# A change to a kernel

A Trainium2 kernel in Tile for eight cores. Each change is traced through the code before it is run; then its result is given, and at the end why.

## The inputs

From the reference program:

~~~python
kernel_name = 'mk_conv_preact_d2_conv_nchw256_746050'
~~~

The reference program's inputs, by name, type and shape, before any split over the cores:

~~~text
x: bfloat16 [8, 256, 128, 128]
L0_conv_Wp: bfloat16 [512, 256]
L0_conv_bp: bfloat16 [512]
L0_conv_Wm: bfloat16 [256, 256]
L0_conv_bm: bfloat16 [256]
L0_conv_alpha: bfloat16 [1]
L0_conv_beta: bfloat16 [1]
L1_conv_w1: bfloat16 [16, 256]
L1_conv_w2: bfloat16 [256, 16]
~~~

## The kernel

This version passes the check below.

~~~python
import numpy as np
from concourse import mybir
import concourse.bass as bass
from concourse.libnrt import get_dma_mask_from_physical, PhysicalAddress, logical_to_physical_core_id
BF = mybir.dt.bfloat16
F32 = mybir.dt.float32
ACTF = mybir.ActivationFunctionType
ALU = mybir.AluOpType
AX = mybir.AxisListType
NARM = 128
def input_shard_spec():
    return {"x": (None, None, ("core_a", "core_b"), "hbm")}
def _phys(arm, rank):
    tgt = arm.logical - arm.logical % 8 + rank
    return logical_to_physical_core_id(tgt, 0 if NARM == 128 else arm.logical // 128, trn_type="TRN2")
def _route(arm, rank):
    dst = logical_to_physical_core_id(arm.logical - arm.logical % 8 + rank, 0, trn_type="TRN2")
    pa = PhysicalAddress.from_phys(dst, node_id=arm.node_id_4)
    return pa, get_dma_mask_from_physical(arm.pa.phys, dst)
def _send(cc, arm, targets, src, sem):
    dsts = []
    for rank, ap in targets:
        pa, mask = _route(arm, rank)
        dsts.append(bass.Dst(ap, rid=pa.rid, pnc=pa.pnc, write_sem=sem.sem if hasattr(sem, "sem") else sem))
    cc.remote_dma_fused([bass.RemoteDMATransfer(dma_engine_mask=mask, src=src, dsts=dsts)])
def kernel(tc, ins, outs):
    from contextlib import ExitStack
    nc = tc.nc
    x, Wp, bp, Wm, bm = (ins[k] for k in ("x", "L0_conv_Wp", "L0_conv_bp", "L0_conv_Wm", "L0_conv_bm"))
    alpha, beta, w1, w2 = (ins[k] for k in ("L0_conv_alpha", "L0_conv_beta", "L1_conv_w1", "L1_conv_w2"))
    out = outs[0]
    NI = 8
    V, A, P, G = nc.vector, nc.scalar, nc.tensor, nc.gpsimd
    groups = [list(range(8))]
    pid = nc.sync.partition_id()
    is0 = nc.sync.snap(pid == 0)
    with ExitStack() as es:
        def pool(name, bufs):
            return es.enter_context(tc.sbuf_pool(name=name, bufs=bufs))
        def ppool(name, bufs):
            return es.enter_context(tc.psum_pool(name=name, bufs=bufs))
        const = pool("const", 1)
        xp = pool("xp", 5)
        ro_p = pool("ro", 2)
        yp_p = pool("yp", 2)
        sq_p = pool("sq", 2)
        bt_p = pool("bt", 7)
        oh_p = pool("oh", 5)
        land_p = pool("land", 3)
        w = pool("w", 2)
        w3 = pool("w3", 3)
        u = pool("u", 1)
        sm = pool("sm", 2)
        ps_sim = ppool("ps_sim", 2)
        ps_bt = ppool("ps_bt", 2)
        ps_mm = ppool("ps_mm", 2)
        ps_ag = ppool("ps_ag", 1)
        ps_s = ppool("ps_s", 1)
        early_ms = tc.manual_schedule()
        early_ms.__enter__()
        pv_ = nc.vector.partition_id()
        hb = nc.vector.snap(pv_ % 2)
        hg = nc.gpsimd.snap(nc.gpsimd.partition_id() % 2)
        nc.scalar.preload_act_table_set("natural_log_exp_and_others")
        eyeb_np = np.eye(128, dtype=np.float32)
        grp_np = np.kron(np.eye(16), np.ones((8, 8))).astype(np.float32)
        b32_np = np.kron(np.eye(4), np.ones((32, 32))).astype(np.float32)
        cmask_np = np.zeros((128, 2, 2), np.float32)
        for pch in range(128):
            cmask_np[pch, (pch // 32) // 2, (pch // 32) % 2] = 1
        par_np = np.zeros((128, 4), np.float32)
        par_np[0::2, 0] = 1
        par_np[1::2, 1] = 1
        par_np[:, 2:4] = -par_np[:, 0:2]
        ex_np = np.zeros((128, 128), np.float32)
        ex_np[0:16] = grp_np[0:128:8]
        cst = np.concatenate([eyeb_np, grp_np, b32_np, cmask_np.reshape(128, 4), par_np, ex_np], axis=1)
        cst_sb = const.tile([128, 520], F32, name="cst_sb")
        xt0 = xp.tile([128, 2, 2, 1024], BF, name="xt")
        for a in range(2):
            nc.sync.dma_start(out=xt0[:, :, a, :], in_=x[0, 128 * a:128 * a + 128].rearrange("p (k h) w -> p k (h w)", k=2))
        nc.sync.dma_start(out=cst_sb[:], in_=nc.inline_tensor(cst, name="cst_all")[:, :])
        idf = cst_sb[:, 0:128]
        grp = cst_sb[:, 128:256]
        cmask = cst_sb[:, 384:388].rearrange("p (a b) -> p a b", a=2)
        exp16 = cst_sb[0:16, 392:520]
        par = cst_sb[:, 388:392]
        dm = const.tile([128, 2], F32, name="dm")
        dg_np = np.zeros((8, 2), np.float32)
        for r in range(8):
            if r % 2 == r // 4:
                dg_np[r, (r // 2) % 2] = 1
        dgt = nc.inline_tensor(dg_np, name="dgt")
        stg = land_p.tile([128, 7, 1024], BF, name="land")
        wst = stg[:, 0, 0:1024].rearrange("p (g c) -> p g c", g=4)
        nc.scalar.dma_start(out=wst, in_=Wp.rearrange("(g p) c -> p g c", p=128))
        wmst = stg[:, 1, 0:512].rearrange("p (g c) -> p g c", g=2)
        nc.scalar.dma_start(out=wmst, in_=Wm.rearrange("(g p) c -> p g c", p=128))
        w1st = stg[0:16, 2, 0:256]
        nc.scalar.dma_start(out=w1st, in_=w1[:, :])
        w2st = stg[:, 3, 0:32].rearrange("p (g c) -> p g c", g=2)
        nc.scalar.dma_start(out=w2st, in_=w2.rearrange("(g p) c -> p g c", p=128))
        bpv_st = stg[:, 4, 0:512]
        nc.sync.dma_start(out=bpv_st, in_=bp.rearrange("(o d) -> o d", o=1).to_broadcast([128, 512]))
        ab_st = const.tile([128, 2], BF, name="ab_st")
        nc.sync.dma_start(out=ab_st[:, 0:1], in_=alpha.rearrange("(o f) -> o f", o=1).to_broadcast([128, 1]))
        nc.sync.dma_start(out=ab_st[:, 1:2], in_=beta.rearrange("(o f) -> o f", o=1).to_broadcast([128, 1]))
        bst = const.tile([128, 2], BF, name="bst")
        nc.sync.dma_start(out=bst[:], in_=bm.rearrange("(g p) -> p g", p=128))
        nc.sync.dma_start(out=dm[:], in_=dgt[bass.ds(pid, 1), :].to_broadcast([128, 2]))
        S = {}
        NPIX = 1.0 / (8 * 128 * 128)
        junk = const.tile([128, 2048], BF, name="junk")
        d0 = S[0] = {"xt": xt0}
        d0["own"] = w.tile([128, 64], F32, name="own")
        d0["st1"] = sm.tile([128, 4], F32, name="st1")
        for a in range(2):
            A.activation(junk[:].rearrange("p (k f) -> p k f", k=2), xt0[:, :, a, :], ACTF.Square, accum_out=d0["st1"][:, 2 + a:3 + a])
            for k in range(2):
                V.tensor_reduce(out=d0["own"][:, 32 * a + 16 * k:32 * a + 16 * k + 16].rearrange("p (g b) -> p g b", g=2),
                                in_=xt0[:, k, a, :].rearrange("p (g h b e) -> p g b h e", g=2, h=8, b=8), axis=AX.XY, op=ALU.add)
        V.tensor_reduce(out=d0["st1"][:, 0:2], in_=d0["own"][:].rearrange("p (a b) -> p a b", a=2), axis=AX.X, op=ALU.add)
        idb = const.tile([128, 128], BF, name="idb")
        V.tensor_copy(out=idb[:], in_=idf)
        b32 = const.tile([128, 128], BF, name="b32")
        V.tensor_copy(out=b32[:], in_=cst_sb[:, 256:384])
        bmc = const.tile([128, 2], F32, name="bmc")
        V.tensor_copy(out=bmc[:], in_=bst[:])
        bpp = const.tile([128, 2], F32, name="bpp")
        bpt = sq_p.tile([128, 2, 128], F32, name="bpt", tag="sq")
        V.tensor_tensor(out=bpt[:].rearrange("p g (f j) -> p g f j", f=4), in0=bpv_st.rearrange("p (g f t j) -> p t g f j", g=2, f=4, t=2)[:, 0],
                        in1=idf.rearrange("p (o f j) -> p o f j", o=1, f=4).to_broadcast([128, 2, 4, 32]), op=ALU.mult)
        V.tensor_reduce(out=bpp[:], in_=bpt[:], axis=AX.X, op=ALU.add)
        bpv = const.tile([128, 4, 32], F32, name="bpv")
        bpv5 = bpv_st.rearrange("p (g f t j) -> p g f t j", g=4, f=2, t=2)
        V.tensor_scalar(out=bpv[:], in0=bpv5[:, :, 0, 1, :], scalar1=par[:, 0:1], scalar2=None, op0=ALU.mult)
        V.scalar_tensor_tensor(out=bpv[:], in0=bpv5[:, :, 1, 1, :], scalar=par[:, 1:2], in1=bpv[:], op0=ALU.mult, op1=ALU.add)
        abf = const.tile([128, 2], F32, name="abf")
        V.tensor_copy(out=abf[:], in_=ab_st[:])
        WpT = const.tile([128, 2, 2, 8, 32], BF, name="WpT")
        for g in range(4):
            pt = ps_bt.tile([128, 4, 128], BF, name="bt_ps")
            for a in range(2):
                P.transpose(pt[:, a, :], wst[:, g, 128 * a:128 * a + 128], idb[:])
            for a in range(2):
                for t in range(2):
                    V.tensor_copy(out=WpT[:, a, t, 2 * g:2 * g + 2, :],
                                  in_=pt[:, a, :].rearrange("p (f t j) -> p t f j", f=2, t=2)[:, t])
        YV, CVS = [], []
        for i in range(5):
            t_ = const.tile([128, 2, 8, 33], BF, name=f"yv{i}")
            G.memset(t_[:, :, :, 32:33], 1.0)
            YV.append(t_)
        for i in range(2):
            t_ = const.tile([128, 4, 33], F32, name=f"cvs{i}")
            G.memset(t_[:, :, 32:33], 1.0)
            CVS.append(t_)
        Tbds = []
        for i in range(2):
            tb = const.tile([128, 4, 2, 32], BF, name=f"tbd{i}")
            G.memset(tb[:], 0.0)
            Tbds.append(tb)
        lnk = const.tile([128, 1], F32, name="lnk")
        V.memset(lnk[:], 10 * float(np.log(2.0)))
        def group_stats(mean, src4, r_):
            V.tensor_scalar(out=mean, in0=src4[:, 0:2], scalar1=NPIX, scalar2=None, op0=ALU.mult)
            t2 = sm.tile([128, 2], F32, name="gs_t2")
            V.scalar_tensor_tensor(out=t2[:], in0=mean, scalar=-1.0, in1=mean, op0=ALU.mult, op1=ALU.mult)
            V.scalar_tensor_tensor(out=t2[:], in0=src4[:, 2:4], scalar=NPIX, in1=t2[:], op0=ALU.mult, op1=ALU.add)
            V.tensor_scalar(out=t2[:], in0=t2[:], scalar1=0.0, scalar2=1e-5, op0=ALU.max, op1=ALU.add)
            A.activation(t2[:], t2[:], ACTF.Ln)
            A.activation(r_, t2[:], ACTF.Exp, scale=-0.5)
        WmT = w1T = w2T = None
        def consts2():
            nonlocal WmT, w1T, w2T
            WmT = const.tile([128, 2, 256], BF, name="WmT")
            for a in range(2):
                pt = ps_bt.tile([128, 4, 128], BF, name="bt_ps")
                for g in range(2):
                    P.transpose(pt[:, g, :], wmst[:, g, 128 * a:128 * a + 128], idb[:])
                V.tensor_copy(out=WmT[:, a, :], in_=pt[:, 0:2, :].rearrange("p g d -> p (g d)"))
            w1T = const.tile([128, 2, 16], F32, name="w1T")
            w2T = const.tile([16, 2, 128], F32, name="w2T")
            pt = ps_bt.tile([128, 4, 128], BF, name="bt_ps")
            for a in range(2):
                P.transpose(pt[:, a, 0:16], w1st[:, 128 * a:128 * a + 128], idb[0:16, 0:16])
                P.transpose(pt[0:16, 2 + a, :], w2st[:, a, :], idb[:])
            V.tensor_copy(out=w1T[:], in_=pt[:, 0:2, 0:16])
            V.tensor_copy(out=w2T[:], in_=pt[0:16, 2:4, :])
        ev = {}
        def at(slot, phase, fn, *args):
            ev.setdefault((slot, phase), []).append((fn, args))
        def load(n):
            d = S[n] = {}
            xt = d["xt"] = xp.tile([128, 2, 2, 1024], BF, name="xt")
            if n < 5:
                V.memset(xt[:, 0, :, 0:1], 0.0)
            for a in range(2):
                nc.sync.dma_start(out=xt[:, :, a, :], in_=x[n, 128 * a:128 * a + 128].rearrange("p (k h) w -> p k (h w)", k=2))
        def px(n, a, b, ln=512):
            o = b * ln
            return S[n]["xt"][:, o // 1024, a, o % 1024:o % 1024 + ln]
        def p_pool(n, a):
            d = S[n]
            xt = d["xt"]
            if a == 0:
                d["own"] = w.tile([128, 64], F32, name="own")
                d["st1"] = sm.tile([128, 4], F32, name="st1")
            t1 = d["t1", a] = sq_p.tile([128, 4, 256], F32, name="v1a", tag="sq")
            for k in range(2):
                xa = xt[:, k, a, :].rearrange("p (h f) -> p h f", h=2)
                G.tensor_tensor(out=t1[:, 2 * k:2 * k + 2], in0=xa[:, :, 0:256], in1=xa[:, :, 256:512], op=ALU.add)
            G.tensor_tensor(out=t1[:, :, 0:128], in0=t1[:, :, 0:128], in1=t1[:, :, 128:256], op=ALU.add)
            G.tensor_tensor(out=t1[:, :, 0:64], in0=t1[:, :, 0:64], in1=t1[:, :, 64:128], op=ALU.add)
        def p_sq(n, a):
            d = S[n]
            A.activation(junk[:].rearrange("p (k f) -> p k f", k=2), d["xt"][:, :, a, :], ACTF.Square, accum_out=d["st1"][:, 2 + a:3 + a])
        def p_red(n, a):
            d = S[n]
            V.tensor_reduce(out=d["own"][:, 32 * a:32 * a + 32].rearrange("p (g b) -> p g b", g=4),
                            in_=d.pop(("t1", a))[:, :, 0:64].rearrange("p g (b e) -> p g b e", e=8), axis=AX.X, op=ALU.add)
        def p_stat(n):
            d = S[n]
            own, st = d["own"], d["st1"]
            V.tensor_reduce(out=st[:, 0:2], in_=own[:].rearrange("p (a b) -> p a b", a=2), axis=AX.X, op=ALU.add)
        def r1(n):
            d = S[n]
            s4g = d["s4g"] = sm.tile([128, 4], F32, name="s4g")
            V.tensor_reduce(out=s4g[:], in_=d["every"][:].rearrange("p r f -> p f r"), axis=AX.X, op=ALU.add)
            pb = d["pb"] = u.tile([128, 2, 64], BF, name="pb")
            V.tensor_scalar(out=pb[:].rearrange("p a (m s) -> p a m s", m=2), in0=d["pl"][:].rearrange("p m (a s) -> p a m s", a=2), scalar1=1.0 / 64, scalar2=None, op0=ALU.mult)
        def r2(n):
            d = S[n]
            pss = ps_s.tile([128, 512], F32, name="small")
            P.matmul(pss[:, 0:4], lhsT=grp, rhs=d["s4g"][:], start=True, stop=True)
            mean = sm.tile([128, 2], F32, name="mean1")
            rr = d["rr"] = sm.tile([128, 2], F32, name="rr1")
            group_stats(mean[:], pss, rr[:])
            mm = d["mm"] = sm.tile([128, 2, 2], BF, name="mm")
            V.tensor_copy(out=mm[:, 0, :], in_=mean[:])
            V.tensor_tensor(out=mm[:, 1, :], in0=mean[:], in1=mm[:, 0, :], op=ALU.subtract)
        def r3(n):
            d = S[n]
            Ws = d["Ws"] = w.tile([128, 2, 512], BF, name="Ws")
            for a in range(2):
                V.tensor_scalar(out=Ws[:, a, :], in0=WpT[:, a].rearrange("p t f j -> p (t f j)"), scalar1=d["rr"][:, a:a + 1], scalar2=None, op0=ALU.mult)
        def r4(n):
            d = S[n]
            Ws, mm, pb = d["Ws"], d["mm"], d["pb"]
            psb = ps_s.tile([128, 512], F32, name="small")
            for g in range(2):
                for a in range(2):
                    P.matmul(psb[:, 2 * g:2 * g + 2], lhsT=Ws[:, a, 128 * g:128 * g + 128], rhs=mm[:, :, a], start=(a == 0 and g == 0), stop=(a == 1), skip_group_check=True)
            for h in range(2):
                for a in range(2):
                    P.matmul(psb[:, 256:512], lhsT=mm[:, h, a:a + 1].to_broadcast([128, 128]), rhs=Ws[:, a, 256:512], start=False, stop=(h == 1 and a == 1), skip_group_check=True)
            bpc = d["bpc"] = sm.tile([128, 2], F32, name="bpc")
            pb2 = psb[:, 0:4].rearrange("p (g h) -> p g h", g=2)
            V.tensor_tensor(out=bpc[:], in0=bpp[:], in1=pb2[:, :, 0], op=ALU.subtract)
            V.tensor_tensor(out=bpc[:], in0=bpc[:], in1=pb2[:, :, 1], op=ALU.subtract)
            bsel = d["bsel"] = w3.tile([128, 4, 32], F32, name="bsel")
            pv = psb[:, 256:512].rearrange("p (g f j) -> p g f j", g=4, f=2)
            V.scalar_tensor_tensor(out=bsel[:], in0=pv[:, :, 0, :], scalar=par[:, 2:3], in1=bpv[:], op0=ALU.mult, op1=ALU.add)
            V.scalar_tensor_tensor(out=bsel[:], in0=pv[:, :, 1, :], scalar=par[:, 3:4], in1=bsel[:], op0=ALU.mult, op1=ALU.add)
        def r5(n):
            d = S[n]
            Ws, bpc, pb = d["Ws"], d["bpc"], d["pb"]
            psc = ps_s.tile([128, 512], F32, name="small")
            for g in range(2):
                for a in range(2):
                    P.matmul(psc[:, 64 * g:64 * g + 64], lhsT=Ws[:, a, 128 * g:128 * g + 128], rhs=pb[:, a],
                             start=(a == 0 and g == 0), stop=(a == 1), skip_group_check=True)
            cp = d["cp"] = u.tile([128, 128], F32, name="cp")
            csq = d["csq"] = u.tile([128, 128], BF, name="csq")
            for g in range(2):
                A.activation(cp[:, 64 * g:64 * g + 64], psc[:, 64 * g:64 * g + 64], ACTF.Identity, bias=bpc[:, g:g + 1])
                A.activation(csq[:, 64 * g:64 * g + 64], psc[:, 64 * g:64 * g + 64], ACTF.Square, bias=bpc[:, g:g + 1])
            pbd = d["pbd"] = u.tile([128, 2, 64, 2], BF, name="pbd")
            V.tensor_copy(out=pbd[:], in_=pb[:].rearrange("p a (s o) -> p a s o", o=1).to_broadcast([128, 2, 64, 2]))
        def r6(n):
            d = S[n]
            psn = ps_s.tile([128, 512], F32, name="small")
            P.matmul(psn[:, 0:128], lhsT=b32[:], rhs=d["csq"][:], start=True, stop=True)
            cn = d["cn"] = u.tile([128, 128], F32, name="cn")
            V.tensor_scalar(out=cn[:], in0=psn[:, 0:128], scalar1=1e-24, scalar2=float(2.0 ** 20), op0=ALU.max, op1=ALU.mult)
            A.activation(cn[:], cn[:], ACTF.Ln)
            A.activation(cn[:], cn[:], ACTF.Exp, scale=-0.5, bias=lnk[:])
        def r7(n):
            d = S[n]
            cn, cp = d["cn"], d["cp"]
            V.scalar_tensor_tensor(out=cn[:], in0=cn[:], scalar=abf[:, 0:1], in1=cp[:], op0=ALU.mult, op1=ALU.mult)
            cbd = d["cbd"] = w.tile([128, 2, 2, 64, 2], BF, name="cbd")
            for m in range(2):
                for fp in range(2):
                    A.activation(cbd[:, :, m, :, fp], cn[:].rearrange("p (g s) -> p g s", g=2), ACTF.Copy, scale=cmask[:, m, fp:fp + 1])
        def r8(n):
            d = S[n]
            pbd, Ws = d["pbd"], d["Ws"]
            psv = ps_s.tile([128, 512], F32, name="small")
            for a in range(2):
                P.matmul(psv[:, 0:256], lhsT=pbd[:, a].rearrange("p s o -> p (s o)"), rhs=Ws[:, a, 256:512], start=(a == 0), stop=(a == 1))
            cvs = d["cvs"] = CVS[n % 2]
            pv4 = psv[:, 0:256].rearrange("p (g f j) -> p g f j", g=4, f=2)
            A.activation(cvs[:, :, 0:32], pv4[:, :, 0, :], ACTF.Copy, scale=par[:, 0:1])
            V.scalar_tensor_tensor(out=cvs[:, :, 0:32], in0=pv4[:, :, 1, :], scalar=par[:, 1:2], in1=cvs[:, :, 0:32], op0=ALU.mult, op1=ALU.add)
        def yconv(n, b, g):
            d = S[n]
            if b % 2 == 0 and g == 0:
                d["yp", b // 2] = yp_p.tile([128, 2, 1024], BF, name="yp")
            if g == 0:
                d["ysq", b] = sq_p.tile([128, 2, 512], BF, name="ysq")
            yp, ysq = d["yp", b // 2], d["ysq", b]
            pm = ps_mm.tile([128, 512], F32, name="mm")
            for a in range(2):
                P.matmul(pm[:], lhsT=d["Ws"][:, a, 128 * g:128 * g + 128], rhs=px(n, a, b), start=(a == 0), stop=(a == 1))
            sl = slice(512 * (b % 2), 512 * (b % 2) + 512)
            A.activation(yp[:, g, sl], pm[:], ACTF.Identity, bias=d["bpc"][:, g:g + 1])
            if g == 0:
                V.tensor_tensor(out=ysq[:, g, :], in0=yp[:, g, sl], in1=yp[:, g, sl], op=ALU.mult)
            else:
                A.activation(ysq[:, g, :], pm[:], ACTF.Square, bias=d["bpc"][:, g:g + 1])
        def norm(n, b):
            d = S[n]
            ysq = d.pop(("ysq", b))
            psq = ps_s.tile([128, 512], F32, name="small")
            for q in range(4):
                for g in range(2):
                    P.matmul(psq[:, 8 * q + 4 * g:8 * q + 4 * g + 4], lhsT=ysq[:, g, 128 * q:128 * q + 128], rhs=b32[:, 0:128:32], start=(q == 0 and g == 0), stop=True, skip_group_check=True)
            inv = d["inv", b] = sm.tile([128, 32], F32, name="inv")
            V.tensor_scalar(out=inv[:], in0=psq[:, 0:32], scalar1=1e-24, scalar2=float(2.0 ** 20), op0=ALU.max, op1=ALU.mult)
            A.activation(inv[:], inv[:], ACTF.Ln)
            A.activation(inv[:], inv[:], ACTF.Exp, scale=-0.5, bias=lnk[:])
        def sim(n, t):
            d = S[n]
            q = t % 8
            pq = d["sim", t] = ps_sim.tile([128, 512], F32, name="sim")
            for g in range(2):
                P.matmul(pq[:, 256 * g:256 * g + 256], lhsT=d["yp", t // 8][:, g, 128 * q:128 * q + 128], rhs=d["cbd"][:, g].rearrange("p a s b -> p (a s b)"),
                         start=(g == 0), stop=True, skip_group_check=True)
        def maxeq(n, t):
            d = S[n]
            pq = d.pop(("sim", t))
            if t % 4 == 0:
                d["mx", t // 4] = sm.tile([128, 32], F32, name="mx")
            if t % 2 == 0:
                d["oh", t // 2] = oh_p.tile([128, 2, 512], BF, name="oh")
            mx, oh = d["mx", t // 4], d["oh", t // 2]
            j = 8 * (t % 4)
            V.tensor_reduce(out=mx[:, j:j + 8].rearrange("p (g f) -> p g f", f=2), in_=pq[:].rearrange("p (g s f) -> p g f s", g=4, f=2), axis=AX.X, op=ALU.max)
            mxb = mx[:, j:j + 8].rearrange("p (g o f) -> p g o f", g=4, o=1).to_broadcast([128, 4, 64, 2])
            V.tensor_tensor(out=oh[:, t % 2].rearrange("p (g s f) -> p g s f", g=4, f=2), in0=pq[:].rearrange("p (g s f) -> p g s f", g=4, f=2), in1=mxb, op=ALU.is_equal)
        def yval(n, pr):
            d = S[n]
            yv = d["yv", pr] = YV[(8 * n + pr) % 5]
            pm = ps_mm.tile([128, 512], F32, name="mm")
            for qq in range(2):
                for a in range(2):
                    P.matmul(pm[:, 256 * qq:256 * qq + 256], lhsT=px(n, a, 2 * pr + qq, 128), rhs=d["Ws"][:, a, 256:512],
                             start=(qq == 0 and a == 0), stop=(a == 1), skip_group_check=True)
            A.copy(out=yv[:, :, :, 0:32].rearrange("p t f j -> p (t f) j"), in_=pm[:].rearrange("p (f j) -> p f j", j=32))
        def z1(n, b):
            d = S[n]
            z = d["z", b] = sm.tile([128, 32], F32, name="z")
            V.tensor_tensor(out=z[:], in0=d.pop(("mx", b))[:], in1=d.pop(("inv", b))[:], op=ALU.mult)
            V.tensor_scalar(out=z[:], in0=z[:], scalar1=abf[:, 1:2], scalar2=-80.0, op0=ALU.add, op1=ALU.max)
            A.activation(z[:], z[:], ACTF.Exp, scale=-1.0)
        def z2(n, b):
            d = S[n]
            z = d.pop(("z", b))
            mv = d["mv", b] = sm.tile([128, 32], BF, name="mv")
            V.tensor_scalar(out=z[:], in0=z[:], scalar1=1.0, scalar2=None, op0=ALU.add)
            with nc.allow_low_precision("bf16 weights"):
                V.reciprocal(out=mv[:], in_=z[:])
        def mul(n, pr):
            d = S[n]
            mv = d["mv", pr // 2]
            t2 = pr % 2
            E_ = V
            mvb = mv[:, 16 * t2:16 * t2 + 16].rearrange("p (g o f) -> p g o f", g=8, o=1).to_broadcast([128, 8, 64, 2])
            ov = d["oh", pr][:].rearrange("p t (g s f) -> p (t g) s f", g=4, f=2)
            E_.tensor_tensor(out=ov, in0=ov, in1=mvb, op=ALU.mult)
        def scat(n, t):
            d = S[n]
            pr = t // 2
            if t == 0:
                d["pag"] = ps_ag.tile([128, 4, 66], F32, name="pag")
            if t % 2 == 0:
                d["pbt"] = ps_bt.tile([128, 8, 128], BF, name="bt_ps")
            if t % 4 == 0:
                d["BT", t // 4] = bt_p.tile([128, 4, 512], BF, name="BT")
            pag, pbt, oh, yv = d["pag"], d["pbt"], d["oh", pr], d["yv", pr]
            for g in range(4):
                lw = oh[:, t % 2, 128 * g:128 * g + 128]
                P.matmul(pag[:, g, :], lhsT=lw, rhs=yv[:, t % 2, 2 * g:2 * g + 2, :].rearrange("p f j -> p (f j)"),
                         start=(t == 0 and g == 0), stop=(t == 15), skip_group_check=True)
                P.transpose(pbt[:, 2 * g + t % 2, :], lw, idb[:])
            if t % 2 == 1:
                d.pop(("oh", pr)), d.pop(("yv", pr))
                BT = d["BT", t // 4]
                A.copy(out=BT[:, :, 256 * (pr % 2):256 * (pr % 2) + 256], in_=pbt[:].rearrange("p (g t) l -> p g (t l)", g=4))
            if t == 15:
                part = d["part"] = u.tile([128, 4, 33], F32, name="part")
                V.tensor_scalar(out=part[:], in0=pag[:, :, 0:33], scalar1=par[:, 0:1], scalar2=None, op0=ALU.mult)
                V.scalar_tensor_tensor(out=part[:], in0=pag[:, :, 33:66], scalar=par[:, 1:2], in1=part[:], op0=ALU.mult, op1=ALU.add)
        def d1(n):
            d = S[n]
            part, l2, cvs = d["part"], d["l2"], d["cvs"]
            tot = d["tot"] = u.tile([128, 4, 33], F32, name="tot")
            V.tensor_tensor(out=tot[:], in0=part[:], in1=cvs[:], op=ALU.add)
            V.tensor_tensor(out=tot[:], in0=tot[:], in1=l2[:], op=ALU.add)
            rc = sm.tile([128, 4], F32, name="rc")
            V.reciprocal(out=rc[:], in_=tot[:, :, 32])
            V.tensor_tensor(out=tot[:, :, 0:32], in0=tot[:, :, 0:32], in1=rc[:].rearrange("p (g o) -> p g o", o=1).to_broadcast([128, 4, 32]), op=ALU.mult)
            V.tensor_tensor(out=tot[:, :, 0:32], in0=tot[:, :, 0:32], in1=d["bsel"][:], op=ALU.add)
            tb = Tbds[n % 2]
            for f in range(2):
                A.activation(tb[:, :, f, :], tot[:, :, 0:32], ACTF.Copy, scale=par[:, f:f + 1])
        def d3(n):
            d = S[n]
            tb = Tbds[n % 2]
            ptt = ps_bt.tile([128, 8, 128], BF, name="bt_ps")
            for i in range(2):
                P.transpose(ptt[:, i, :], tb[:, 2 * i:2 * i + 2].rearrange("p g f j -> p (g f j)"), idb[:])
            Tt = d["Tt"] = u.tile([128, 2, 128], BF, name="Tt")
            V.tensor_copy(out=Tt[:], in_=ptt[:, 0:2, :])
        def d4(n):
            d = S[n]
            Tt = d["Tt"]
            Gs = d["Gs"] = u.tile([128, 4, 256], BF, name="Gs", tag="gs")
            for gg in range(2):
                sl = slice(64 * gg, 64 * gg + 64)
                pg = ps_mm.tile([128, 512], F32, name="mm")
                for g2 in range(2):
                    P.matmul(pg[:, 256 * g2:256 * g2 + 256], lhsT=Tt[sl, g2, :], rhs=WmT[sl, g2, :], start=(g2 == 0), stop=True, skip_group_check=True)
                A.copy(out=Gs[:, gg::2, :], in_=pg[:].rearrange("p (g d) -> p g d", g=2))
        def dconv(n, c):
            d = S[n]
            Gs = d["Gs"]
            b, a = c // 2, c % 2
            if c == 0:
                d["sa"] = sm.tile([128, 2, 4], F32, name="sa")
                d["st2"] = sm.tile([128, 6], F32, name="st2")
                d["trc"] = sm.tile([128, 2, 2], F32, name="trc")
                d["sq2"] = sm.tile([128, 2, 4], F32, name="sq2")
            xv = px(n, a, b)
            BT = d["BT", b]
            pm = ps_mm.tile([128, 512], F32, name="mm")
            act = True
            for g in range(4):
                P.matmul(pm[:], lhsT=Gs[:, g, 128 * a:128 * a + 128], rhs=BT[:, g, :], start=(g == 0), stop=(g == 3 and not act))
            acc = d["sa"][:, a, b:b + 1]
            if act:
                P.matmul(pm[:], lhsT=idb[:], rhs=xv, start=False, stop=True)
                A.activation(xv, pm[:], ACTF.Identity, bias=bmc[:, a:a + 1], accum_out=acc)
                if n == NI - 1:
                    V.scalar_tensor_tensor(out=junk[:, 512 * b:512 * b + 512], in0=xv, scalar=1.0, in1=xv, op0=ALU.mult, op1=ALU.mult, accum_out=d["sq2"][:, a, b:b + 1])
                    if b == 3:
                        diag(n, a)
            else:
                V.scalar_tensor_tensor(out=xv, in0=pm[:], scalar=bmc[:, a:a + 1], in1=xv, op0=ALU.add, op1=ALU.add, accum_out=acc)
        def d5(n, a):
            d = S[n]
            A.activation(junk[:].rearrange("p (k f) -> p k f", k=2), d["xt"][:, :, a, :], ACTF.Square, accum_out=d["st2"][:, 2 + a:3 + a])
            diag(n, a)
        def diag(n, a):
            d = S[n]
            xt, trc = d["xt"], d["trc"]
            base = xt[:, 0, a, :]
            tmp = sm.tile([128, 2, 2], F32, name="dtmp")
            for k in range(2):
                cand = bass.AP(tensor=base.tensor, offset=base.offset + 2048 * k + 16 * k, ap=[base.ap[0], [32, 2], [65, 16]])
                V.tensor_reduce(out=tmp[:, k, :], in_=cand, axis=AX.X, op=ALU.add)
            V.tensor_tensor(out=trc[:, a, :], in0=tmp[:, 0, :], in1=tmp[:, 1, :], op=ALU.add)
        def d6(n):
            d = S[n]
            st, trc = d["st2"], d["trc"]
            V.tensor_reduce(out=st[:, 0:2], in_=d["sa"][:], axis=AX.X, op=ALU.add)
            if n == NI - 1:
                V.tensor_reduce(out=st[:, 2:4], in_=d["sq2"][:], axis=AX.X, op=ALU.add)
            V.tensor_tensor(out=trc[:], in0=trc[:], in1=dm[:].rearrange("p (o k) -> p o k", o=1).to_broadcast([128, 2, 2]), op=ALU.mult)
            V.tensor_reduce(out=st[:, 4:6], in_=trc[:], axis=AX.X, op=ALU.add)
        def f1(n):
            d = S[n]
            s6 = d["s6"] = sm.tile([128, 6], F32, name="s6")
            V.tensor_reduce(out=s6[:], in_=d["every2"][:].rearrange("p r f -> p f r"), axis=AX.X, op=ALU.add)
        def f2(n):
            d = S[n]
            s6 = d["s6"]
            psg = ps_s.tile([128, 512], F32, name="small")
            P.matmul(psg[:, 0:4], lhsT=grp, rhs=s6[:, 0:4], start=True, stop=True)
            mean = d["mean2"] = sm.tile([128, 2], F32, name="mean2")
            rr = d["rr2"] = sm.tile([128, 2], F32, name="rr2")
            group_stats(mean[:], psg, rr[:])
        def f3(n):
            d = S[n]
            s6, mean, rr = d["s6"], d["mean2"], d["rr2"]
            yc = sm.tile([128, 2], F32, name="yc")
            V.scalar_tensor_tensor(out=yc[:], in0=s6[:, 4:6], scalar=1.0 / 128, in1=mean[:], op0=ALU.mult, op1=ALU.subtract)
            V.tensor_tensor(out=yc[:], in0=yc[:], in1=rr[:], op=ALU.mult)
            psh = ps_s.tile([128, 512], F32, name="small")
            for a in range(2):
                P.matmul(psh[0:16, 0:1], lhsT=w1T[:, a, :], rhs=yc[:, a:a + 1], start=(a == 0), stop=(a == 1))
            h = d["h"] = sm.tile([16, 1], F32, name="h")
            V.tensor_scalar(out=h[:], in0=psh[0:16, 0:1], scalar1=0.0, scalar2=None, op0=ALU.max)
        def f4(n):
            d = S[n]
            psz = ps_s.tile([128, 512], F32, name="small")
            for a in range(2):
                P.matmul(psz[:, a:a + 1], lhsT=w2T[:, a, :], rhs=d["h"][:], start=(a == 0), stop=True, skip_group_check=True)
            sg = d["sg"] = sm.tile([128, 2], F32, name="sg")
            V.tensor_scalar(out=sg[:], in0=psz[:, 0:2], scalar1=-1.0, scalar2=80.0, op0=ALU.mult, op1=ALU.min)
            A.activation(sg[:], sg[:], ACTF.Exp)
        def f5(n):
            d = S[n]
            xt, sg, rr, mean = d["xt"], d["sg"], d["rr2"], d["mean2"]
            V.tensor_scalar(out=sg[:], in0=sg[:], scalar1=1.0, scalar2=None, op0=ALU.add)
            V.reciprocal(out=sg[:], in_=sg[:])
            V.tensor_tensor(out=sg[:], in0=sg[:], in1=rr[:], op=ALU.mult)
            Ac = sm.tile([128, 2], F32, name="Ac")
            V.tensor_scalar(out=Ac[:], in0=sg[:], scalar1=1.0, scalar2=None, op0=ALU.add)
            Bc = sm.tile([128, 2], F32, name="Bc")
            V.scalar_tensor_tensor(out=Bc[:], in0=sg[:], scalar=-1.0, in1=mean[:], op0=ALU.mult, op1=ALU.mult)
            sx = d["sx"] = u.tile([128, 2, 1024], BF, name="sx")
            ro = d["ro"] = ro_p.tile([128, 2, 16, 128], BF, name="ro")
            xm = xt[:].rearrange("p k a f -> p (k a f)")
            for a in range(2):
                V.tensor_scalar(out=sx[:, a, :], in0=xm[:, bass.ds(2048 * (1 - hb) + 1024 * a, 1024)], scalar1=Ac[:, a:a + 1], scalar2=Bc[:, a:a + 1], op0=ALU.mult, op1=ALU.add)
            d["Ac"], d["Bc"] = Ac, Bc
        def f5b(n):
            d = S[n]
            ro, Ac, Bc = d["ro"], d["Ac"], d["Bc"]
            xm = d["xt"][:].rearrange("p k a f -> p (k a f)")
            for a in range(2):
                E_ = V if n >= NI - 2 else G
                hq = hb if n >= NI - 2 else hg
                E_.tensor_scalar(out=ro[:, a, :, bass.ds(64 * hq, 64)], in0=xm[:, bass.ds(2048 * hq + 1024 * a, 1024)].rearrange("p (r c) -> p r c", c=64), scalar1=Ac[:, a:a + 1], scalar2=Bc[:, a:a + 1], op0=ALU.mult, op1=ALU.add)
        def f6(n):
            d = S[n]
            E_, hq = (V, hb) if n == NI - 1 else (G, hg)
            E_.tensor_copy(out=d["ro"][:].rearrange("p a r c -> p (a r) c")[:, :, bass.ds(64 * (1 - hq), 64)], in_=d["rx"][:].rearrange("p a (r c) -> p (a r) c", c=64))
        blk = {}
        def enter(B):
            outs_, bid = [], 0
            its = sorted(comms[B])
            for kind, n, j in its:
                d = S[n]
                if kind == "E1":
                    d["every"] = u.tile([128, 8, 4], F32, name="every1")
                    d["pl"] = u.tile([128, 2, 64], F32, name="pl")
                    outs_ += [d["every"][:], d["pl"][:]]
                elif kind == "E2":
                    d["l2"] = u.tile([128, 4, 33], F32, name="l2")
                    outs_.append(d["l2"][:])
                elif kind == "E3":
                    d["every2"] = u.tile([128, 8, 6], F32, name="every2")
                    outs_.append(d["every2"][:])
                elif kind == "E5":
                    d["rx"] = u.tile([128, 2, 1024], BF, name="rx")
                    outs_.append(d["rx"][:])
                else:
                    if (n, j) in ((6, 3), (7, 3)):
                        ts = [bt_p.tile([128, 4, 512], BF, name="BT") for _ in range(4)]
                        aps = [ts[i // 2][:, 2 * (i % 2):2 * (i % 2) + 2, :].rearrange("p g l -> p (g l)") for i in range(7)]
                        whole = [t[:] for t in ts[0:3]] + [ts[3][:, 0:2, :]]
                    else:
                        t = land_p.tile([128, 7, 1024], BF, name="land")
                        aps, whole = [t[:, i, :] for i in range(7)], [t[:]]
                    d["land", j] = aps, whole
                    outs_ += whole
            ns = len(its) + sum(k == "E1" for k, _, _ in its)
            cm = tc.collective(replica_groups=groups, shared_outs=outs_, sems=ns, stream="s%d" % (order.index(B) % 2), alternate_barrier_sems=True)
            blk[B] = (cm, cm.__enter__(), its)
        def body(B):
            cm, cc, its = blk.pop(B)
            si = iter(cc.sems)
            sems = {it: [next(si) for _ in range(2 if it[0] == "E1" else 1)] for it in its}
            def bcast(it):
                kind, n, j = it
                if kind in ("E1", "E3"):
                    d = S[n]
                    ev_, pay = (d["every"], d["st1"]) if kind == "E1" else (d["every2"], d["st2"])
                    inc = cc.remote_dma_broadcast_einops(ev_[:], pay[:], remote_sem=sems[it][0], repeat="R p f -> S p R f")
                    cc.wait_inc(sems[it][0], inc, acquire=[ev_[:]])
            late = any(it[0] == "E2" for it in its)
            if not late:
                for it in its:
                    bcast(it)
            p2p = [it for it in its if it[0] != "E3"]
            if p2p:
                for arm in tc.SwitchCoreId([mybir.EngineType.Pool], n=NARM):
                    r = arm.logical % 8
                    sent = False
                    for it in p2p:
                        kind, n, j = it
                        d = S[n]
                        sem = sems[it][-1]
                        if kind == "E1":
                            m = (r // 2) % 2
                            G.tensor_copy(out=d["pl"][:, m, :], in_=d["own"][:])
                            _send(cc, arm, [(r ^ 2, d["pl"][:, m, :])], d["own"][:], sem)
                            sent = True
                        elif kind == "E2":
                            _send(cc, arm, [(r ^ 2, d["l2"][:])], d["part"][:], sem)
                            sent = True
                        elif kind == "E5":
                            _send(cc, arm, [(r ^ 1, d["rx"][:])], d["sx"][:], sem)
                            sent = True
                        elif r != 0:
                            src = d["ro"][:, j // 2].rearrange("p r c -> p (r c)")[:, 1024 * (j % 2):1024 * (j % 2) + 1024]
                            _send(cc, arm, [(0, d["land", j][0][r - 1])], src, sem)
                            sent = True
                    if not sent:
                        cc.wait_entry_barrier(synchronizes=[ap for k, n, j in p2p for ap in S[n]["land", j][1]])
                    if r == 0:
                        for it in p2p:
                            if it[0] == "E4":
                                cc.wait_inc(sems[it][0], 80, acquire=S[it[1]]["land", it[2]][1])
            for it in p2p:
                d = S[it[1]]
                if it[0] != "E4":
                    cc.wait_inc(sems[it][-1], 16, acquire=[d[{"E1": "pl", "E2": "l2", "E5": "rx"}[it[0]]][:]])
            if late:
                for it in its:
                    bcast(it)
            cm.__exit__(None, None, None)
        def store(n, j):
            d = S[n]
            a, h = j // 2, j % 2
            o = out[n, 128 * a:128 * a + 128].rearrange("p (r h f) w -> p r h (f w)", r=8, h=2)
            nc.sync.dma_start(out=o[:, 0, h, :], in_=d["ro"][:, a].rearrange("p r c -> p (r c)")[:, 1024 * h:1024 * h + 1024], cond=is0)
            for r in range(1, 8):
                nc.sync.dma_start(out=o[:, r, h, :], in_=d["land", j][0][r - 1], cond=is0)
            if j == 3:
                S.pop(n)
        comms = {}
        def comm(B, *it):
            comms.setdefault(B, []).append(it)
        at(-4, 8, consts2)
        for n in range(NI):
            T = 16 * n
            if n:
                at((0, -13, -4, 4, 10)[n] if n < 5 else T - 28, 9, load, n)
                for a in range(2):
                    at(T - 26 + 2 * a, 3, p_pool, n, a)
                    at(T - 26 + 2 * a if n > 1 else -3 + a, 3.1, p_sq, n, a)
                    at(T - 24 + 2 * a if n > 1 else a, 0, p_red, n, a)
                at(T - 22 if n > 1 else 1, 0, p_stat, n)
            comm(T - 18 if n != 1 else 2, "E1", n, 0)
            ro_ = (-14, -12, -11, -9, -8, -7, -5, -4) if n != 1 else (-11, -10, -9, -8, -7, -6, -5, -4)
            for s_, r_ in zip(ro_, (r1, r2, r3, r4, r5, r6, r7, r8)):
                at(T + s_, 7, r_, n)
            for c in range(8):
                at(T - 6 + 2 * c, 3, yconv, n, c // 2, c % 2)
            for b, s_ in enumerate((-1, 3, 7, 11)):
                at(T + s_, 4, norm, n, b)
            for t in range(16):
                at(T + t - 1, 1, sim, n, t)
                at(T + t, 2, maxeq, n, t)
                at(T + 5 + t, 6, scat, n, t)
            for pr in range(8):
                at(T + 2 * pr + 2, 5, yval, n, pr)
                at(T + 4 * (pr // 2) + 4 + pr % 2, 5, mul, n, pr)
            for b in range(4):
                at(T + 4 * b + 3, 5, z1, n, b)
                at(T + 4 * b + 4, 0, z2, n, b)
            comm(T + 22, "E2", n, 0)
            at(T + 25, 0, d1, n)
            at(T + 26, 7, d3, n)
            at(T + 27, 7, d4, n)
            for c in range(8):
                at(T + 28 + c, 3, dconv, n, c)
            if n < NI - 1:
                at(T + 35, 8, d5, n, 0)
                at(T + 36, 8, d5, n, 1)
            at(T + (36 if n == NI - 1 else 37), 8, d6, n)
            oE = 42 if n < 6 else 38 if n == 6 else 36
            o5 = 46 if n < 7 else 45
            o4 = (50, 54, 58, 62) if n < 6 else (49, 54, 57, 59) if n == 6 else (49, 52, 55, 58)
            comm(T + oE, "E3", n, 0)
            if n < 6:
                at(T + 42, 9.5, f1, n)
                at(T + 43, 7, f2, n)
                at(T + 44, 0, f3, n)
                at(T + 44, 7, f4, n)
                at(T + 45, 7, f5, n)
            else:
                at(T + oE + 3, 7, f1, n)
                at(T + oE + 4, 0, f2, n)
                at(T + oE + 4, 7, f3, n)
                at(T + oE + 5, 0, f4, n)
                at(T + oE + 5, 7, f5, n)
            comm(T + o5, "E5", n, 0)
            at(T + o5 + 1 if n < 6 else T + oE + 5, 7, f5b, n)
            at(T + o5 + 3, 7, f6, n)
            for j in range(4):
                comm(T + o4[j], "E4", n, j)
                at(T + o4[j] + 3, 9, store, n, j)
        order = sorted(comms)
        for B in order:
            at(B - 2, 9, enter, B)
            at(B, 9, body, B)
        for key in sorted(ev):
            if key[0] <= -4:
                for fn, args in ev[key]:
                    fn(*args)
        early_ms.__exit__(None, None, None)
        with tc.manual_schedule(engines={mybir.EngineType.Pool, mybir.EngineType.SP}):
            for key in sorted(ev):
                if -4 < key[0] < 133:
                    for fn, args in ev[key]:
                        fn(*args)
            with tc.manual_schedule():
                for key in sorted(ev):
                    if key[0] >= 133:
                        for fn, args in ev[key]:
                            fn(*args)
~~~

## The check

Each version is built for the chip and then run in the instruction-level simulator with its race detector on. The run must end, and the outputs must be finite and agree with the reference within bounds. A version can fail by a data race, a semaphore race, a deadlock, NaN or inf, wrong values, a read of memory that it has not written, or a refusal by the build. The simulator fills memory that was never written with NaN and refuses most reads of bytes that still belong to an earlier tile. Tile gives a tile its slot at its first write; tiles of one tag take their slots in the order in which the code first writes them, while other ready work may be reordered; a deadlock over slots is found when the kernel is built. The race detector takes semaphore waits and drains, with what follows from them, as order. Queue order serves between TensorE's matmuls and transposes, except in the row-tile case below; on another engine it does not order a compute instruction's write after an earlier compute instruction's read, whatever the distance. It also counts as data races, when nothing orders them, two engines on one PSUM bank and 32-partition quadrant, reads included; two matmuls from different row tiles of one tiling mode into one bank and quadrant; and two Pool instructions in which different Q7 cores both read or both write the same 16 partitions, the cores being counted from each operand's start partition. A wait on an engine's compute instruction covers its earlier compute instructions. Most reads of SBUF or PSUM bytes last written under another tensor's name are refused, padding included.

## Change 1, to the kernel above

~~~diff
--- before.py
+++ after.py
@@ -585,7 +585,8 @@
             if not late:
                 for it in its:
                     bcast(it)
-            p2p = [it for it in its if it[0] != "E3"]
+            p2p = [it for it in its if it[0] not in ("E3", "E6")]
+            second = [it for it in its if it[0] == "E6"]
             if p2p:
                 for arm in tc.SwitchCoreId([mybir.EngineType.Pool], n=NARM):
                     r = arm.logical % 8
@@ -619,6 +620,16 @@
                 d = S[it[1]]
                 if it[0] != "E4":
                     cc.wait_inc(sems[it][-1], 16, acquire=[d[{"E1": "pl", "E2": "l2", "E5": "rx"}[it[0]]][:]])
+            for kind, n, j in second:
+                d = S[n]
+                f6(n)
+                for arm in tc.SwitchCoreId([mybir.EngineType.Pool], n=NARM):
+                    r = arm.logical % 8
+                    if r:
+                        src = d["ro"][:, j // 2].rearrange("p r c -> p (r c)")[:, 1024 * (j % 2):1024 * (j % 2) + 1024]
+                        _send(cc, arm, [(0, d["land", j][0][r - 1])], src, sems[kind, n, j][0])
+                    else:
+                        cc.wait_inc(sems[kind, n, j][0], 80, acquire=d["land", j][1])
             if late:
                 for it in its:
                     bcast(it)
@@ -675,7 +686,7 @@
             at(T + (36 if n == NI - 1 else 37), 8, d6, n)
             oE = 42 if n < 6 else 38 if n == 6 else 36
             o5 = 46 if n < 7 else 45
-            o4 = (50, 54, 58, 62) if n < 6 else (49, 54, 57, 59) if n == 6 else (49, 52, 55, 58)
+            o4 = (50, 54, 58, 62) if n < 5 else (47, 51, 54, 58) if n == 5 else (47, 50, 54, 57) if n == 6 else (47, 48, 51, 54)
             comm(T + oE, "E3", n, 0)
             if n < 6:
                 at(T + 42, 9.5, f1, n)
@@ -691,9 +702,13 @@
                 at(T + oE + 5, 7, f5, n)
             comm(T + o5, "E5", n, 0)
             at(T + o5 + 1 if n < 6 else T + oE + 5, 7, f5b, n)
-            at(T + o5 + 3, 7, f6, n)
+            if n < 5:
+                at(T + o5 + 3, 7, f6, n)
             for j in range(4):
-                comm(T + o4[j], "E4", n, j)
+                if n >= 5 and j == 0:
+                    comm(T + o5, "E6", n, 0)
+                else:
+                    comm(T + o4[j], "E4", n, j)
                 at(T + o4[j] + 3, 9, store, n, j)
         order = sorted(comms)
         for B in order:
~~~

### Trace

1. The diff, hunk by hunk.
- Hunk 1: `p2p` now leaves out "E3" and "E6", and a list `second` holds the "E6" items of a block.
- Hunk 2: after the 16-count waits of `p2p`, each E6 item runs `f6(n)`. It then sends slice 0 of `ro` to core 0's `land` tile from ranks 1 to 7, and rank 0 waits for 80.
- Hunk 3: `o4` becomes (47, 51, 54, 58) for n=5, (47, 50, 54, 57) for n=6 and (47, 48, 51, 54) for n=7.
- Hunk 4: `f6` is scheduled by slot only for n<5. For n>=5, j=0 becomes an E6 item in the block of E5, at `T + o5`. Stores follow `o4` + 3.

2. Do the E6 items get landing tiles and semaphores? In `enter`, "E6" matches no named branch, so the `else` branch allocates `land_p.tile([128, 7, 1024], ...)` and sets `d["land", 0]`. `ns = len(its) + ...` counts the item, and `sems` gives it one semaphore under the key ("E6", n, 0). The send uses `sems[kind, n, j][0]`, the same tuple. Names and keys agree.

3. Blocks from 110 on, with T = 80, 96, 112 for n = 5, 6, 7:
- E5+E6 sit at 126, 142 and 157.
- E4 for n=5 sits at 131, 134, 138; for n=6 at 146, 150, 153; for n=7 at 160, 163, 166.
- E3 of n=7 is at 148. E4 of n=4 stays at 114, 118, 122, 126.

Block 126 therefore holds ("E4",4,3), ("E5",5,0), ("E6",5,0). The smallest gap is 2 (146, 148, 150). `body(X)` is appended before `enter(X+2)` in the same slot and phase, so the previous block closes before the next one opens, and stream parity alternates.

4. Can the three `land` slots run out? `enter(126)` at slot 124 takes (4,3) and (5,0).
- At that point (4,2) is still held until its store at 125. (4,0) and (4,1) were stored at 117 and 121, so two slots are free.
- (5,1) enters at 129, after (4,2)'s store at 125. (5,2) enters at 132, after (4,3)'s store at 129. (5,3) enters at 136, after (5,0)'s store at 130.
- (6,0) enters at 140, after (5,1)'s store at 134. (6,1) enters at 144, after 137. (6,2) enters at 148, after 141.
- (7,0) enters at 155, after (6,0)'s store at 146. (7,1) enters at 158, after 149. (7,2) enters at 161, after 153.

Each allocation follows the release in code order, so no slot cycle is found here.

5. The BT tiles used as landing space: (6,3) enters at 151, after the last `dconv` of n=7 at 147. (7,3) enters at 164, after (6,3)'s store at 156. Seven slots suffice for four plus three, and the first four are released before the second group's fourth tile.

6. Who writes `ro` before the new send? `ro` is [128, 2, 16, 128] and has two writers. `f5b` writes columns `bass.ds(64 * hq, 64)` for both values of a. `f6` writes columns `bass.ds(64 * (1 - hq), 64)` from `rx`. The sent slice for j=0 is `d["ro"][:, 0]` flattened, bytes of rows r = 0 to 7 with all 128 columns. Both halves are needed.

7. Order for n=7. `f5b` is scheduled by `T + oE + 5` = 112+36+5 = 153, phase 7. E6 runs at 157 in `body`, after the wait on `rx`, with `f6(7)` on V. Both halves are written before the send. `d["ro"]` is created in `f5`, listed in the same slot and phase as `f5b` but registered earlier, so the list order holds. That case closes.

8. Order for n=6. `f5b` is at 96+38+5 = 139, and E6 is at 142. `f6(6)` reads `rx` after `cc.wait_inc(..., 16, acquire=[rx])`. This closes too.

9. Order for n=5. The schedule line kept as context is `at(T + o5 + 1 if n < 6 else T + oE + 5, 7, f5b, n)`. With n=5 the first arm applies: 80+46+1 = 127. E6 is in `body(126)`, slot 126, phase 9. The events run as `for key in sorted(ev)`, so (126, 9) precedes (127, 7). Is `f5b(5)` called anywhere earlier? No other call exists. `f5(5)` at slot 125 writes only `sx`, `sg`, `Ac`, `Bc`; it makes the `ro` tile without writing it.

10. So in block 126 `f6(5)` is the first write of `ro[5]`, and it fills 64 of every 128 columns. The send on ranks 1 to 7 reads all 128 columns of eight rows. The other 64 columns have no writer under this tile's name before the read. The code puts `f5b(5)` on Pool after it, and dependencies follow code order, so the later write can only be held back behind the send, never moved ahead of it.

11. What lies in those bytes? `ro_p` has two slots, so `ro[5]` takes the slot of an earlier image, `ro[3]`, whose last send is at 110 and last store at 113. The unwritten columns are last written under the earlier tile's name, and such a read is refused. No schedule avoids this.

12. Before the change, (5,0) was sent at 130, after `f5b` at 127 and `f6` at 129. The move to 126 is what loses the first of these.

13. Remaining places. GpSimd `f6` reads and writes SBUF only, which its engine allows. Rank 0 waits 80 as E4 does; the counts per sender depend on `get_dma_mask_from_physical`, which is not printed. Rank 0's own `store(5,0)` at 130 comes after `f5b(5)` at 127, so only the remote rows are affected.

14. Forecast: nothing printed points to a build deadlock or a space refusal. The certain fault is the send of `ro[5]` before `f5b(5)`, a read of half a tile that this tile never wrote, met in block 126 on every core that sends.

Verdict before the run: it reads memory that it has not written, or goes out of bounds (chance of passing: 4 in 100).

### Result

The version read memory that it had not written, or went out of bounds.

~~~text
concourse.bass_interp.WorkerFailure: Worker process crashed during simulation: 3 (exit code 1), 4 (exit code 1), 8 (exit code 1)
Worker 3 raised RuntimeError: Attempt to read data for sbuf tensor ro_11618 (id: 640) accessed memory that's potentially conflicting with
- ro_8468 (line 524, id: 503)
(The other workers' errors are in this exception's `raised`, and on stderr.)
~~~

## Trying a fix

Steps 9 to 11 found this: `ro_11618` is likely `ro[5]`, and `ro_8468` the earlier tile in its slot, `ro[3]`. This repair places `f5b(5)` after `f5(5)` at slot 125 and before `body(126)`; slot 125, phase 7 keeps E6 in E5's block.

~~~diff
--- before.py
+++ after.py
@@ -702,5 +702,5 @@
                 at(T + oE + 5, 7, f5, n)
             comm(T + o5, "E5", n, 0)
-            at(T + o5 + 1 if n < 6 else T + oE + 5, 7, f5b, n)
+            at(T + o5 + 1 if n < 5 else T + 45 if n == 5 else T + oE + 5, 7, f5b, n)
             if n < 5:
                 at(T + o5 + 3, 7, f6, n)
~~~

`f5b(5)` is registered after `f5(5)` for slot 125, phase 7, so `Ac`, `Bc` and the tile exist, and both halves of `ro[5]` are written before its send. The previous tile in that slot is last stored at 113. No new tile or wait is added. The remaining risk is that the first fault hid one in the second switch of the E6 blocks, whose rank 0 arm holds only a declaration, or in the landing buffers of images 6 and 7. Chance of passing: 77 in 100.

The patched version passed the check.

The run confirms that `f5b(5)` at slot 125 removes the refused read and that nothing hidden behind it fails the check; the patched version was not run on a chip. The patch cures the fault and keeps every part of the change. It gives up the place of `f5b(5)` behind block 126: on Pool it now stands ahead of that block's sends. Key (126, 7) would also precede `body(126)` at (126, 9).

## Why change 1 failed

The deciding rule comes from the check: most reads of bytes last written under another tensor's name are refused, and the send's read here is one of them, so every column of `ro[5]` needs a write under its own name before a send reads it. Before the change, (5,0) stood in its own block at 130, behind `f5b(5)` at 127 and `f6(5)` at 129.

A chip would be harmed, as the code shows: stale columns of another image would land on core 0 and be stored into `out`. A chip was not run.

The trace in hindsight. Steps 9 to 11 decided it, and they hold. Recounted, the blocks, the `land` and BT releases, and the `f5b` slots 139 and 153 agree with the code.

Step 13 left the 80 count open because `get_dma_mask_from_physical` is not printed; the patched version keeps that count and passes, which settles it for the check. The same pass bears out the `land` and BT slot accounts of steps 4 and 5. The choice of `ro[3]` in step 11 fits the message, which names only an earlier `ro` tile.

To carry over. When a send is moved to an earlier slot, list every writer of the sent bytes and compare its slot with the new one for each image separately, since the schedule here differs between `n < 6` and the last two.
